# A change to a kernel

A Trainium2 kernel in raw Bass. Each change is traced through the code before it is run; then its result is given, and at the end why.

## The inputs

The reference program's inputs, by name, type and shape:

~~~text
x: float32 [2, 2048, 512]
ctx_1024: float32 [2, 77, 512]
mask_1x1xSxS2_ik0: int32 [1, 1, 2048, 77]
L0_attn_W_in: float32 [512, 2048]
L0_attn_b_in: float32 [2048]
L0_attn_W_xproj: float32 [1024, 32]
L0_attn_b_xproj: float32 [32]
L0_attn_W_dt: float32 [1024, 1024]
L0_attn_b_dt: float32 [1024]
L0_attn_W_out: float32 [1024, 512]
L0_attn_b_out: float32 [512]
L0_attn_A_log: float32 [1024, 16]
L0_attn_D_param: float32 [1024]
L0_xattn_wq_w: float32 [512, 512]
L0_xattn_wq_b: float32 [512]
L0_xattn_wk_w: float32 [512, 512]
L0_xattn_wk_b: float32 [512]
L0_xattn_wv_w: float32 [512, 512]
L0_xattn_wv_b: float32 [512]
L0_xattn_wo_w: float32 [512, 512]
L0_xattn_wo_b: float32 [512]
L0_ffn_W1: float32 [512, 2048]
L0_ffn_b1: float32 [2048]
L0_ffn_quantum_phases: float32 [2048]
L0_ffn_quantum_weights_real: float32 [2048]
L0_ffn_quantum_weights_imag: float32 [2048]
L0_ffn_W2: float32 [2048, 512]
L0_ffn_b2: float32 [512]
~~~

## The kernel

This version passes the check below. Parts that the changes do not touch are left out, as marked.

~~~python
import math
from contextlib import ExitStack
import concourse.bass as bass
from concourse import mybir
FP32 = mybir.dt.float32
FP16 = mybir.dt.float16
INT32 = mybir.dt.int32
ALU = mybir.AluOpType
ACT = mybir.ActivationFunctionType
AXIS_X = mybir.AxisListType.X
P = 128
BATCH, SEQ, D = 2, 2048, 512
TOKENS = BATCH * SEQ
KD = D // P
INNER, NSTATE = 1024, 16
NJ = INNER // P
CTX = 77
HEADS = 16
DK = D // HEADS
# ... lines 20 to 22 left out
CHUNKS = TOKENS // TC
# ... lines 24 to 26 left out
UNSCALE = 1.0 / W_SCALE
# ... lines 28 to 31 left out
TS = 512
NC = TOKENS // TS
PER_SEQ = SEQ // TS
QUADS = 4
PAIRS = NJ * 8
TOTAL = NC * PAIRS
H_GROUPS = 4
SUMS_BEHIND = 5
OUT_TILES = 16
W_OUT_AT, OUT_AT = 15, 24
def pieces_before(n):
    return n * (NJ * 3 + 1) + (2 if n else 0)
class Plan:
    def __init__(self, n):
        self.n = n
        self.base = max(n - 1, 0) * PAIRS
# ... lines 48 to 61 left out
        at, places = start, {}
        for name in self.order:
            long = name in ("dt4", "dt5", "dt6", "dt7") and 2 <= n < NC - 1 or name == "dt3" and 3 <= n < NC - 1
            count = 2 if name[0] in "uz" else 4 if long else 3
            places[name] = tuple(range(at, at + count))
            at += count
# ... lines 68 to 73 left out
class OutTile:
    def __init__(self, i):
        at = OUT_AT + i // 2 * 5 + i % 2 * 3
        self.pieces = {at + n: ks for n, ks in enumerate(((0, 4), (4, NJ)) if i % 2 else ((0, 3), (3, 6), (6, NJ)))}
        self.first, self.last = at, max(self.pieces)
OUTS = [OutTile(i) for i in range(OUT_TILES)]
def k_range(kn, places, place):
    cuts = {1: (0, kn), 2: (0, kn // 2, kn), 3: (0, 3, 6, kn), 4: (0, 2, 4, 6, kn)}[len(places)]
    i = places.index(place)
    return cuts[i], cuts[i + 1]
PLANS = [Plan(n) for n in range(NC)]
def producing(pair):
    c = pair // PAIRS
    return [(plan, pair - plan.base) for plan in PLANS[c:c + 2]]
def selective_scan_phase(nc, a):
    with ExitStack() as ctx:
        def sb(name, shape, dt=FP32):
            return ctx.enter_context(nc.sbuf_tensor(name, shape, dt))
        def ps(name, shape):
            return ctx.enter_context(nc.psum_tensor(name, shape, FP32))
        def sem(name):
            return ctx.enter_context(nc.semaphore(name))
# ... lines 96 to 100 left out
        w_xp = [sb(f"w_xp_{n}", [P, NJ, 2 * NSTATE], FP16) for n in ("high", "low")]
        b_in = sb("b_in", [P, 2 * NJ])
        b_dt = sb("b_dt", [P, NJ])
        b_xp = sb("b_xp", [2 * NSTATE, 1])
        d_skip = sb("d_skip", [P, NJ])
        decay = sb("decay", [P, NJ * NSTATE])
        carry = sb("carry", [P, NJ * NSTATE])
        zero = sb("zero", [P, 1])
        spread = sb("spread", [P, QUADS, P], FP16)
        gather = sb("gather", [P, QUADS, 32])
        spread_bc = sb("spread_bc", [2 * NSTATE, 2, P])
        x_t = sb("x_t", [P, 2, TS])
        x16 = [sb(f"x_{n}", [P, KD, TS], FP16) for n in ("high", "low")]
        u = sb("u", [P, NJ, TS])
        u16 = [sb(f"u_{n}", [P, NJ, TS], FP16) for n in ("high", "low")]
        zs = sb("zs", [P, 2, TS])
        w_xp32 = zs[:, 0, 0:NJ * 2 * NSTATE].rearrange("p (k n) -> p k n", k=NJ)
        uz = sb("uz", [P, 2, 2, TS])
        soft = sb("soft", [P, 2, TS])
        dt = sb("dt", [P, 2, TS])
        dt16 = sb("dt16", [P, 2, NJ, TS], FP16)
        dtu16 = sb("dtu16", [P, 2, NJ, TS], FP16)
# ... lines 123 to 128 stand in the diff
        y_ps = ps("y_ps", [P, TS])
        pj = ps("pj", [P, TS])
        s_w = [sem(f"a_weights_{n}_loaded") for n in range(6)]
        s_wh, s_wl = sem("a_weights_high"), sem("a_weights_low")
        s_small, s_const, s_decay = sem("a_small_loaded"), sem("a_constants"), sem("a_decay_ready")
        s_x = [sem("a_x_first_half"), sem("a_x_second_half")]
        s_xh, s_xl = sem("a_x_high"), sem("a_x_low")
        s_pj, s_ev = sem("a_projected"), sem("a_evacuated")
        s_us, s_uh, s_ul, s_uout = sem("a_u_silu"), sem("a_u_high"), sem("a_u_low"), sem("a_u_stored")
        s_zs, s_zout = sem("a_z_silu"), sem("a_z_stored")
        s_sexp, s_soft, s_dt, s_dtu = sem("a_soft_exp"), sem("a_soft_ln"), sem("a_dt_ready"), sem("a_dtu_ready")
        s_dhi, s_dlo = sem("a_dt_high"), sem("a_dt_low")
# ... lines 141 to 146 stand in the diff
        s_yout = [sem("a_y_stored_even"), sem("a_y_stored_odd")]
        s_wor, s_woh, s_wol = (sem(f"a_w_out_{n}") for n in ("loaded", "high", "low"))
        s_bcst, s_brep, s_crep = sem("a_bc_stored"), sem("a_b_replicated"), sem("a_c_replicated")
        s_yraw = [sem(f"a_y_tile_loaded_{g}") for g in range(4)]
        s_yh, s_yl, s_op, s_oe = sem("a_y_high"), sem("a_y_low"), sem("a_out_projected"), sem("a_out_evacuated")
        s_first = sem("a_first_rows_loaded")
        s_fb = sem("a_first_bias_added")
        s_ost = [sem("a_out_stored_even"), sem("a_out_stored_odd")]
# ... lines 155 to 158 left out
        stages = (h[:, 0, :, :], h[:, 1, :, :],
                  dt16[:, :, :, :].rearrange("p s j t -> p (s j t)").bitcast(FP32),
                  dtu16[:, :, :, :].rearrange("p s j t -> p (s j t)").bitcast(FP32),
                  h[:, 2, :, :], uz[:, :, :, :].rearrange("p s w t -> p (s w) t"))
        pieces = []
        for n, (name, cols) in enumerate((("w_in", slice(0, 512)), ("w_in", slice(512, 1024)),
                                          ("w_dt", slice(0, 512)), ("w_dt", slice(512, 1024)),
                                          ("w_in", slice(1024, 1536)), ("w_in", slice(1536, 2048)))):
            w, kn = (w_in, KD) if name == "w_in" else (w_dt, NJ)
            where = (slice(None), slice(None), cols)
# ... lines 169 to 178 stand in the diff
            def next_x(n, part):
                sp.wait_ge(s_xl, 2 * n + part)
                load_x(n, part, x_t)
            def store_u(n, part):
                sp.wait_ge(s_uh, 2 * n + part + 1)
                sp.dma_start(a["u_t"].rearrange("(j p) t -> p j t", p=P)[:, 4 * part:4 * part + 4, n * TS:(n + 1) * TS],
                             u[:, 4 * part:4 * part + 4, :]).then_inc(s_uout, 16)
            def store_z(n, pair):
                sp.wait_ge(s_zs, 4 * n + pair + 1)
                sp.dma_start(a["z_t"].rearrange("(j p) t -> p j t", p=P)[:, 2 * pair:2 * pair + 2, n * TS:(n + 1) * TS],
                             zs[:, :, :]).then_inc(s_zout, 16)
            def load_u(c, j):
# ... lines 191 to 194 left out
                sp.dma_start(uz[:, n % 2, 0, :], a["u_t"][j * P:(j + 1) * P, c * TS:(c + 1) * TS]).then_inc(s_ux[n % 2], 16)
            def load_z(c, j):
# ... lines 197 to 200 left out
                sp.dma_start(uz[:, n % 2, 1, :], a["z_t"][j * P:(j + 1) * P, c * TS:(c + 1) * TS]).then_inc(s_zx[n % 2], 16)
            def store_y(n):
                c, j = n // NJ, n % NJ
                sp.wait_ge(s_y, n + 1)
                sp.dma_start(a["y_t"][j * P:(j + 1) * P, c * TS:(c + 1) * TS], uz[:, n % 2, 1, :]).then_inc(s_yout[n % 2], 16)
            def replicate_bc(n):
# ... lines 207 to 209 left out
                if n >= 2:
                    sp.wait_ge(s_m1, (n - 1) * PAIRS)
                    sp.wait_ge(s_hc, (n - 1) * PAIRS)
                for w, (dst, done) in enumerate(((b_rep, s_brep), (c_rep, s_crep))):
                    for r in range(P // NSTATE):
                        sp.dma_start(dst[r * NSTATE:(r + 1) * NSTATE, n % 2, :], a["bc"][n, w * NSTATE:(w + 1) * NSTATE, :])\
                            .then_inc(done, 16)
# ... lines 217 to 223 left out
            sp.dma_start(decay[:, :], a["a_log"]).then_inc(s_small, 16)
# ... lines 225 to 243 left out
                store_y(1)
                load_u(0, 3)
                load_z(0, 3)
                store_z(0, 3)
                next_x(1, 1)
                store_y(2)
            def step(c, j):
# ... lines 251 to 256 stand in the diff
                    next_x(c + 1, 0)
                if j == 1:
                    store_z(c, 2)
                if j == 2:
                    store_z(c, 3)
                if more or j == 0:
                    store_y(c * NJ + j - 1)
                if more:
                    if j == 6:
                        replicate_bc(c + 1)
                    if j == 2:
                        next_x(c + 1, 1)
                    if j == 4:
                        store_u(c + 1, 0)
                    if j == 5:
# ... lines 272 to 277 stand in the diff
                    sp.wait_ge(s_wol, i + 1)
                else:
                    sp.wait_ge(s_yl, 2 * (i - 3))
                for r in range(2):
                    sp.dma_start(w_out_raw[:, 2 * g + r, :].rearrange("p (q t) -> p q t", q=4),
                                 a["y_t"].rearrange("(j p) t -> p j t", p=P)[:, 4 * r:4 * r + 4, i * P:(i + 1) * P])\
                        .then_inc(s_yraw[g], 16)
            def store_out_tile(i):
                sp.wait_ge(s_oe, i + 1)
                sp.dma_start(a["o"][i * P:(i + 1) * P, :], zs[:, i % 2, :]).then_inc(s_ost[i % 2], 16)
            def last_chunk(s):
                if s == OUT_AT - 2:
                    sp.wait_ge(s_pj, pieces_before(NC))
                    sp.wait_ge(s_dtu, NC * NJ)
                    sp.wait_ge(s_uout, 16 * 2 * NC)
# ... lines 293 to 296 left out
                    sp.wait_ge(s_xl, 2 * NC)
# ... lines 298 to 310 left out
            for c in range(NC):
                for j in range(4 if c == 0 else 0, NJ):
                    step(c, j)
                    if c == NC - 2 and j == 6:
                        sp.wait_ge(s_pj, PLANS[NC - 1].index("u7") + 1)
                        sp.dma_start(w_out_raw, a["w_out"].rearrange("(k p) n -> p k n", p=P)).then_inc(s_wor, 16)
                    if c == NC - 1:
# ... lines 318 to 323 left out
            store_y(NC * NJ - 1)
            for q in range(2):
                sp.wait_ge(s_yout[q], 16 * NC * NJ // 2)
        @block.tensor
        def _(pe):
            def rep_dt(pair):
                c, j, p = place(pair)
                n = c * NJ + j
# ... lines 332 to 344 stand in the diff
                    pe.wait_ge(s_dlo, c * NJ + j + 1)
                if pair >= 1:
                    pe.wait_ge(s_m1, pair)
                for s in range(2):
                    for o in range(2):
                        i = 2 * (p % 2) + o
                        last = nc.tensor.matmul(u_ps[:, o, :], spread[32 * i:32 * i + 32, p // 2, :],
                                                dtu16[32 * i:32 * i + 32, s, j, :], start=(s == 0), stop=(s == 1))
                last.then_inc(s_du, 1)
            def sums(g):
                c, j, q = g // 32, g % 32 // 4, g % 4
                if g < TOTAL // 2 - 1:
# ... lines 357 to 364 left out
                for i in range(4):
                    last = nc.tensor.matmul(y_ps[32 * i:32 * i + 32, :], gather[:, q, :], h[:, g % H_GROUPS, i, :],
# ... lines 367 to 374 left out
            def project(plan, name, w, col, x, k0, k1, kn, dst, width=P, free=None):
# ... lines 376 to 378 left out
                for k in range(k0, k1):
                    last = split_product(nc, dst, [part[:, k, col:col + width] for part in w],
# ... lines 381 to 386 left out
            def produce(plan, s):
# ... lines 388 to 402 left out
                if s in plan.bc:
                    pe.wait_ge(s_ul, 2 * n + 1 + min(plan.bc.index(s), 1))
                    project(plan, "bc", w_xp, 0, u16, *k_range(NJ, plan.bc, s), NJ, pj[0:2 * NSTATE, :], 2 * NSTATE)
            def keep_awake():
                pe.wait_ge(s_ev, pieces_before(NC))
                for k in range(6):
                    nc.tensor.matmul(pj[:, :], w_out[0][:, 0, 0:P], w_out[0][:, 0, :], start=True, stop=True)
            def out_piece(i, s):
                out = OUTS[i]
                k0, k1 = out.pieces[s]
                if s == out.first:
                    if i == 0:
                        pe.wait_ge(s_ev, pieces_before(NC))
# ... lines 416 to 421 left out
                for k in range(k0, k1):
                    tokens = slice(k % 4 * P, k % 4 * P + P)
# ... lines 424 to 434 left out
            for t in range(NJ):
                if t % 4 == 0:
                    pe.wait_ge(s_wl, 1 + t // 4)
                dst = r_ps[:, t, :] if t < 4 else u_ps[:, t - 4, :] if t < 6 else y_ps[:, :] if t == 6 else pj[:, :]
# ... lines 439 to 442 left out
            dt0_ps, bc_ps = r_ps[:, 0, :], r_ps[0:2 * NSTATE, 1, :]
            half = NJ // 2
            pe.wait_ge(s_ul, 1)
            pe.wait_ge(s_wl, 4)
            project(first, "dt0", w_dt, 0, u16, 0, half, NJ, dt0_ps, free=1)
            project(first, "bc", w_xp, 0, u16, 0, half, NJ, bc_ps, 2 * NSTATE, free=2)
            pe.wait_ge(s_ul, 2)
            project(first, "dt0", w_dt, 0, u16, half, NJ, NJ, dt0_ps)
            project(first, "bc", w_xp, 0, u16, half, NJ, NJ, bc_ps, 2 * NSTATE)
            project(first, "dt1", w_dt, P, u16, 0, half, NJ, pj[:, :], free=NJ)
# ... lines 453 to 461 stand in the diff
                if pair + 2 < TOTAL:
                    rep_dtu(pair + 2)
                for plan, s in producing(pair):
                    produce(plan, s)
                s = pair - (NC - 1) * PAIRS
                if PLANS[-1].dt[-1][-1] - PAIRS < s < OUT_AT:
                    if s == PLANS[-1].dt[-1][-1] - PAIRS + 1:
# ... lines 469 to 475 left out
                if pair + 2 < TOTAL:
                    rep_dt(pair + 2)
            sums(TOTAL // 2 - 2)
            sums(TOTAL // 2 - 1)
        @block.scalar
        def _(act):
# ... lines 482 to 488 left out
            def weights_high(n):
                act.wait_ge(s_w[n], 16)
                nc.scalar.activation(pieces[n][2], pieces[n][0], ACT.Copy, scale=W_SCALE).then_inc(s_wh, 1)
            def evacuate_u(plan, t):
# ... lines 493 to 497 left out
                nc.scalar.activation(u[:, t, :], pj[:, :], ACT.Identity, bias=b_in[:, t:t + 1], scale=UNSCALE)\
                    .then_inc(s_ev, 1)
            def silu_u(plan, t):
                tiles = slice(t - 1, t + 1)
# ... lines 502 to 504 left out
            def u_high(n, part):
                tiles = slice(4 * part, 4 * part + 4)
# ... lines 507 to 512 left out
            def evacuate_z(plan, t):
# ... lines 514 to 517 left out
                nc.scalar.activation(zs[:, t % 2, :], pj[:, :], ACT.Identity, bias=b_in[:, NJ + t:NJ + t + 1],
                                     scale=UNSCALE).then_inc(s_ev, 1)
# ... lines 520 to 523 left out
            def evacuate_bc(plan, src):
                act.wait_ge(s_pj, plan.index("bc") + 1)
                if plan.n >= 2:
                    act.wait_ge(s_bcst, 16 * (plan.n - 1))
                nc.scalar.activation(bc[:, :], src, ACT.Identity, bias=b_xp[:, 0:1], scale=UNSCALE).then_inc(s_ev, 1)
            def evacuate_b(plan, src):
                act.wait_ge(s_pj, plan.index("B") + 1)
                nc.scalar.activation(b_rep[:, 0, :], src, ACT.Copy).then_inc(s_ev, 1)
            def evacuate_c(plan, src):
                act.wait_ge(s_pj, plan.index("C") + 1)
# ... lines 534 to 539 stand in the diff
                nc.scalar.activation(dt[:, g % 2, :], src, ACT.Relu, bias=b_dt[:, t:t + 1], scale=UNSCALE)
                nc.scalar.activation(soft[:, g % 2, :], src, ACT.Abs, bias=b_dt[:, t:t + 1], scale=UNSCALE)\
                    .then_inc(s_ev, 1)
            def softplus(plan, t):
                g = plan.n * NJ + t
                act.wait_ge(s_ev, plan.index(f"dt{t}") + 1)
                nc.scalar.activation(soft[:, g % 2, :], soft[:, g % 2, :], ACT.Exp, scale=-1.0).then_inc(s_sexp, 1)
                act.wait_ge(s_sexp, g + 1)
                nc.scalar.activation(soft[:, g % 2, :], soft[:, g % 2, :], ACT.Ln, bias=1.0).then_inc(s_soft, 1)
            def dt_high(plan, t):
# ... lines 550 to 552 left out
                    act.wait_ge(s_wl, 6)
                if n:
                    act.wait_ge(s_rep, (n - 1) * PAIRS + 8 * t + 8)
                    act.wait_ge(s_du, (n - 1) * PAIRS + 8 * t + 8)
                nc.scalar.activation(dt16[:, 0, t, :], dt[:, g % 2, :], ACT.Copy)
                nc.scalar.activation(dtu16[:, 0, t, :], soft[:, g % 2, :], ACT.Copy).then_inc(s_dhi, 1)
            def exps(pair):
                c, j, p = place(pair)
# ... lines 561 to 571 stand in the diff
            def skip(n):
                act.wait_ge(s_ux[n % 2], 16 * (n // 2 + 1))
                nc.scalar.activation(uz[:, n % 2, 0, :], uz[:, n % 2, 0, :], ACT.Copy,
                                     scale=d_skip[:, n % NJ:n % NJ + 1]).then_inc(s_skip, 1)
            def before_exps(plan, s):
                for t in range(NJ):
                    if plan.n and s == plan.u[t][-1]:
                        evacuate_u(plan, t)
# ... lines 580 to 583 left out
                if plan.bc and s == plan.bc[-1]:
                    evacuate_bc(plan, pj[0:2 * NSTATE, :])
# ... lines 586 to 601 left out
            def w_out_high(q):
                if q == 0:
                    act.wait_ge(s_wor, 16)
                    act.wait_ge(s_pj, PLANS[NC - 1].index("z7") + 1)
                rows = slice(2 * q, 2 * q + 2)
                nc.scalar.activation(w_out[0][:, rows, :], w_out_raw[:, rows, :], ACT.Copy, scale=W_SCALE).then_inc(s_woh, 1)
            def y_high(i):
                g = i % 4
                if i == 0:
                    act.wait_ge(s_pj, pieces_before(NC))
# ... lines 612 to 615 left out
            def evacuate_out(i):
                act.wait_ge(s_op, i + 1)
                if i == 2:
                    act.wait_ge(s_zout, 16 * 4 * NC)
                if i >= 4:
                    act.wait_ge(s_ost[i % 2], 16 * (i // 2 - 1))
                nc.scalar.activation(zs[:, i % 2, :], pj[:, :], ACT.Copy, scale=UNSCALE).then_inc(s_oe, 1)
            first = PLANS[0]
            def evacuate_first_u(t):
                act.wait_ge(s_pj, t + 1)
                src = r_ps[:, t, :] if t < 4 else u_ps[:, t - 4, :] if t < 6 else y_ps[:, :] if t == 6 else pj[:, :]
                nc.scalar.activation(u[:, t, :], src, ACT.Silu, bias=b_in[:, t:t + 1], scale=UNSCALE).then_inc(s_ev, 1)
# ... lines 628 to 632 left out
            nc.scalar.activation(w_xp[0][:, :, :], w_xp32[:, :, :], ACT.Copy, scale=W_SCALE).then_inc(s_wh, 1)
            nc.scalar.activation(decay[:, :], decay[:, :], ACT.Exp).then_inc(s_decay, 1)
# ... lines 635 to 645 left out
            evacuate_dt(first, 0, r_ps[:, 0, :])
            softplus(first, 0)
            evacuate_bc(first, r_ps[0:2 * NSTATE, 1, :])
            dt_high(first, 0)
            evacuate_b(first, r_ps[:, 2, :])
            evacuate_c(first, r_ps[:, 3, :])
            act.wait_ge(s_decay, 2)
            exps(0)
            exps(1)
            weights_high(5)
            for pair in range(TOTAL):
                for plan, s in producing(pair):
                    before_exps(plan, s)
                s = pair - (NC - 1) * PAIRS
                for i in range(2, OUT_TILES):
                    if s == OUTS[i].last:
# ... lines 662 to 668 stand in the diff
                    after_exps(plan, q)
                if W_OUT_AT <= s < W_OUT_AT + 4:
                    w_out_high(s - W_OUT_AT)
                for i in range(OUT_TILES):
                    if s == OUTS[i].first - 2:
                        y_high(i)
        @block.vector
        def _(dve):
            def weights_low(high, stage, low, n):
                dve.wait_ge(s_wh, n + 1)
                nc.vector.scalar_tensor_tensor(low, stage, W_SCALE, high, ALU.mult, ALU.subtract).then_inc(s_wl, 1)
            def dbu(pair):
                c, j, p = place(pair)
# ... lines 682 to 685 left out
                elif pair % PAIRS == 0:
                    dve.wait_ge(s_brep, 16 * (P // NSTATE) * c)
                if g >= H_GROUPS:
                    dve.wait_ge(s_sum, g - H_GROUPS + 1)
                o = 2 * (pair % 2)
                nc.vector.tensor_tensor(h[:, g % H_GROUPS, o:o + 2, :], u_ps[:, :, :],
                                        b_rep[:, c % 2:c % 2 + 1, :].broadcast_to([P, 2, TS]), ALU.mult).then_inc(s_m1, 1)
            def scans(pair):
                c, j, p = place(pair)
# ... lines 695 to 707 stand in the diff
                nc.vector.tensor_tensor(uz[:, n % 2, 1, :], y_ps[:, :], uz[:, n % 2, 1, :], ALU.mult).then_inc(s_y, 1)
            def w_out_low(q):
                dve.wait_ge(s_woh, q + 1)
                rows = slice(2 * q, 2 * q + 2)
                nc.vector.scalar_tensor_tensor(w_out[1][:, rows, :], w_out_raw[:, rows, :], W_SCALE, w_out[0][:, rows, :],
                                               ALU.mult, ALU.subtract).then_inc(s_wol, 1)
            def x0_tile(i):
                dve.wait_ge(s_op, i + 1)
                if i == 0:
                    dve.wait_ge(s_first, 32)
                nc.vector.scalar_tensor_tensor(a["x0"][:, i, :], pj[:, :], UNSCALE, a["x0"][:, i, :], ALU.mult, ALU.add)\
# ... lines 719 to 725 left out
            nc.vector.tensor_scalar(decay[:, :], decay[:, :], -1.0, None, ALU.mult).then_inc(s_decay, 1)
# ... lines 727 to 733 left out
            nc.vector.tensor_tensor(dt[:, 0, :], dt[:, 0, :], soft[:, 0, :], ALU.add).then_inc(s_dt, 1)
            dve.wait_ge(s_dt, 1)
            nc.vector.tensor_tensor(soft[:, 0, :], dt[:, 0, :], u[:, 0, :], ALU.mult).then_inc(s_dtu, 1)
            dve.wait_ge(s_dhi, 1)
            nc.vector.tensor_tensor(dt16[:, 1, 0, :], dt[:, 0, :], dt16[:, 0, 0, :], ALU.subtract)
# ... lines 739 to 741 left out
            for pair in range(TOTAL):
                if pair + 1 < TOTAL:
# ... lines 744 to 747 left out
                s = pair - (NC - 1) * PAIRS
# ... lines 749 to 758 left out
            dve.wait_ge(s_carry, TOTAL)
            rows = h[:, (TOTAL - 1) // 2 % H_GROUPS, 2:4, :]
            nc.vector.tensor_tensor(rows, rows, c_rep[:, (NC - 1) % 2:(NC - 1) % 2 + 1, :].broadcast_to([P, 2, TS]), ALU.mult)\
                .then_inc(s_hl, 1)
            gate(NC * NJ - 1)
        @block.gpsimd
        def _(pool):
            def x_low(n, part):
                pool.wait_ge(s_xh, 2 * n + part + 1)
                ks = slice(2 * part, 2 * part + 2)
                nc.gpsimd.tensor_tensor(x16[1][:, ks, :], x_t[:, :, :], x16[0][:, ks, :], ALU.subtract).then_inc(s_xl, 1)
            def u_low(n, part, t0, t1):
                pool.wait_ge(s_uh, 2 * n + part + 1)
                tiles = slice(4 * part + t0, 4 * part + t1)
# ... lines 773 to 775 left out
            def dt_and_dtu(plan, t):
                g = plan.n * NJ + t
                pool.wait_ge(s_soft, g + 1)
                nc.gpsimd.tensor_tensor(dt[:, g % 2, :], dt[:, g % 2, :], soft[:, g % 2, :], ALU.add).then_inc(s_dt, 1)
                pool.wait_ge(s_dt, g + 1)
                pool.wait_ge(s_uh, 2 * plan.n + t // 4 + 1)
                nc.gpsimd.tensor_tensor(soft[:, g % 2, :], dt[:, g % 2, :], u[:, t, :], ALU.mult).then_inc(s_dtu, 1)
            def dt_low(plan, t):
                g = plan.n * NJ + t
                pool.wait_ge(s_dhi, g + 1)
                nc.gpsimd.tensor_tensor(dt16[:, 1, t, :], dt[:, g % 2, :], dt16[:, 0, t, :], ALU.subtract)
                nc.gpsimd.tensor_tensor(dtu16[:, 1, t, :], soft[:, g % 2, :], dtu16[:, 0, t, :], ALU.subtract)\
                    .then_inc(s_dlo, 1)
            def weigh(pair):
                c, j, p = place(pair)
                pool.wait_ge(s_carry, pair + 1)
                if pair == 0:
                    pool.wait_ge(s_ev, PLANS[0].index("C") + 1)
                elif pair % PAIRS == 0:
                    pool.wait_ge(s_crep, 16 * (P // NSTATE) * c)
                o = 2 * (pair % 2)
# ... lines 797 to 802 stand in the diff
                    if n and s == plan.x[part] + 1:
                        x_low(n, part)
                    if n and s == plan.u_high[part] + 1:
                        u_low(n, part, 0, 2)
                    if n and s == plan.u_high[part] + 2:
                        u_low(n, part, 2, 4)
                for t in range(NJ):
                    if n == 0 and t == 0:
# ... lines 811 to 821 left out
            nc.gpsimd.memset(zero[:, :], 0.0).then_inc(s_const, 1)
            nc.gpsimd.memset(spread[:, :, :], 0.0).then_inc(s_const, 1)
            x_low(0, 0)
            for i in range(4):
                pool.wait_ge(s_const, 2 + i)
                nc.gpsimd.affine_select(out=spread[:, :, :], in_=spread[:, :, :], compare_op=ALU.not_equal, fill=1.0,
                                        base=-32 * i, pattern=[[-8, QUADS], [-1, 8], [0, NSTATE]], channel_multiplier=1)\
# ... lines 829 to 831 left out
            nc.gpsimd.affine_select(out=spread_bc[:, :, :], in_=spread_bc[:, :, :], compare_op=ALU.not_equal, fill=1.0,
                                    base=0, pattern=[[-NSTATE, 2], [0, 8], [-1, NSTATE]], channel_multiplier=1)\
# ... lines 834 to 837 left out
            nc.gpsimd.affine_select(out=gather[:, :, :], in_=gather[:, :, :], compare_op=ALU.is_ge, fill=0.0,
                                    base=0, pattern=[[P, QUADS], [-NSTATE, 32]], channel_multiplier=1).then_inc(s_const, 1)
            pool.wait_ge(s_const, 10)
            nc.gpsimd.affine_select(out=gather[:, :, :], in_=gather[:, :, :], compare_op=ALU.is_ge, fill=0.0,
                                    base=NSTATE - 1, pattern=[[-P, QUADS], [NSTATE, 32]], channel_multiplier=-1)\
                .then_inc(s_const, 1)
            nc.gpsimd.memset(a["ident"][:, :], 0.0).then_inc(a["s_ident"], 1)
            pool.wait_ge(a["s_ident"], 1)
            nc.gpsimd.affine_select(out=a["ident"][:, :], in_=a["ident"][:, :], compare_op=ALU.not_equal, fill=1.0,
                                    base=0, pattern=[[-1, P]], channel_multiplier=1).then_inc(a["s_ident"], 1)
            pool.wait_ge(s_dt, 1)
            pool.wait_ge(s_dtu, 1)
            pool.wait_ge(s_dlo, 1)
# ... lines 851 to 856 stand in the diff
                for i in range(OUT_TILES):
                    for r in range(2):
                        if s == OUTS[i].first - 2 + r:
                            y_low(i, r)
                if s == OUT_AT:
                    pool.wait_ge(s_pj, pieces_before(NC))
                    nc.gpsimd.memset(a["kv_inputs"][-1], 1.0).then_inc(a["s_ones"], 1)
                if s == OUT_AT - 2:
                    pool.wait_ge(s_xl, 2 * NC)
# ... lines 866 to 873 left out
TWO_PI = 2.0 * math.pi
# ... lines 875 to 877 left out
def attention_ffn_phase(nc, a):
    with ExitStack() as ctx:
        def sb(name, shape, dt=FP32):
            return ctx.enter_context(nc.sbuf_tensor(name, shape, dt))
        def ps(name, shape):
            return ctx.enter_context(nc.psum_tensor(name, shape, FP32))
        def sem(name):
            return ctx.enter_context(nc.semaphore(name))
        ident = a["ident"]
        w_out = sb("w_out", [P, 2, NJ, D], FP16)
        w_q = sb("w_q", [P, 2, KD, D], FP16)
        w_o = sb("w_o", [P, 2, KD, D], FP16)
# ... lines 890 to 892 left out
        rows = sb("rows", [P, 3, D])
# ... lines 894 to 903 left out
        y16 = sb("y16", [P, 2, NJ, TC], FP16)
# ... lines 905 to 908 left out
        xa16 = sb("xa16", [P, 2, KD, TC], FP16)
        q_t = sb("q_t", [P, KD, TC])
        x2_16 = sb("x2_16", [P, 2, KD, TC], FP16)
# ... lines 912 to 922 left out
        act16 = sb("act16", [P, 2, NF, TC], FP16)
# ... lines 924 to 998 left out
        def _(sp):
# ... lines 1000 to 1012 left out
            def store_projection(i, src):
                sp.wait_ge(s_oe, i + 1)
                load(a["o"].rearrange("(t p) d -> p t d", p=P)[:, EARLY_OUT * NT + i:EARLY_OUT * NT + i + 1, :],
                     src.unsqueeze(1), s_ost)
# ... lines 1017 to 1023 left out
            def first():
# ... lines 1025 to 1030 left out
                for n, name in enumerate(("b_out", "b_o", "b_2")):
                    load(rows[:, n, :], a[name].broadcast_to([P, D]), s_rows)
# ... lines 1033 to 1083 left out
        def _(pe):
            mm = nc.tensor.matmul
            def transposes(src, dst, done):
# ... lines 1087 to 1089 left out
                last.then_inc(done, 1)
# ... lines 1091 to 1135 left out
            def values(batch, ks, bias):
# ... lines 1137 to 1139 left out
                if bias:
# ... lines 1141 to 1161 left out
            def scores(c, t, batch, lanes, ops):
# ... lines 1163 to 1170 left out
                for i in range(HU):
                    for lane in lanes:
                        rows_of = slice(lane * DK, (lane + 1) * DK)
# ... lines 1174 to 1298 left out
        def _(act):
            def weights_high(n):
# ... lines 1301 to 1309 left out
                nc.scalar.activation(pieces[n][2], pieces[n][0], ACT.Copy, scale=W_SCALE).then_inc(s_whi, 1)
            def deviation(n, i, count):
                act.wait_ge(s_mv[n], count)
                nc.scalar.activation(std[:, i, :], mv[:, i, :, 1], ACT.Sqrt, bias=eps[:, 0:1]).then_inc(s_sd[n], 1)
# ... lines 1314 to 1323 left out
            def queries_out(c, tiles):
                for t in tiles:
# ... lines 1326 to 1329 left out
                    nc.scalar.activation(q_t[:, t, :], sps_by_k[:, t, :], ACT.Identity, bias=b_q[:, t:t + 1],
                                         scale=UNSCALE * DK ** -0.5).then_inc(s_q, 1)
# ... lines 1332 to 1338 left out
            def out_evacuated(i, psum):
# ... lines 1340 to 1342 left out
                nc.scalar.activation(o_out[:, :] if i < OPS_FIRST * NT else out_ring[i % NT], psum[:, i % NT, :], ACT.Copy,
                                     scale=UNSCALE).then_inc(s_oe, 1)
            def ring_stored(m):
                act.wait_ge(s_ost, (m + 1) * NT * 16)
            def keys_out():
                act.wait_ge(s_kvp, 1)
                for t in range(KD):
                    last = nc.scalar.activation(k_t[:, :, t, :], keys_psum(t).rearrange("p (b n) -> p b n", b=BATCH),
                                                ACT.Identity, bias=a["b_k"][:, t:t + 1])
# ... lines 1352 to 1356 left out
            def hid_out(b, n):
                act.wait_ge(s_actl, b * NU + max(n - 2, 0))
                act.wait_ge(s_hp, b * NF + 2 * n + 2)
                for i in range(2):
                    f = 2 * n + i
                    nc.scalar.activation(arg[:, n % 3, i, :], fps[:, n % 2, i, :], ACT.Identity,
                                         bias=turns[:, f:f + 1], scale=UNSCALE * 0.1 / TWO_PI)
                for i in range(2):
                    f = 2 * n + i
                    last = nc.scalar.activation(hid[:, n % 3, i, :], fps[:, n % 2, i, :], ACT.Identity,
                                                bias=b_1[:, f:f + 1], scale=UNSCALE)
                last.then_inc(s_h, 1)
            def sine(b, n):
                act.wait_ge(s_fr, b * NU + n + 1)
                nc.scalar.activation(arg[:, n % 3, :, :], arg[:, n % 3, :, :], ACT.Sin, scale=6.283185).then_inc(s_sin, 1)
# ... lines 1372 to 1376 left out
            def exps(c, t):
                act.wait_ge(s_sma, c * NT * 2 + 2 * t + 2)
                nc.scalar.activation(pr[:, t, :, :], pr[:, t, :, :], ACT.Exp).then_inc(s_pexp, 1)
# ... lines 1380 to 1386 left out
            def values_high(c, t):
# ... lines 1388 to 1390 left out
                tokens = slice(t * P, (t + 1) * P)
                nc.scalar.activation(xa16[:, 0, :, tokens], tr_of_tile[:, t, :, :], ACT.Copy).then_inc(s_av, 1)
            def first():
# ... lines 1394 to 1422 left out
                nc.scalar.activation(tmp[:, 0:2, :], tmp[:, 0:2, :], ACT.Sin, scale=6.283185).then_inc(s_par, 1)
# ... lines 1424 to 1518 left out
        def _(dve):
# ... lines 1520 to 1524 left out
            def weights_low(n):
# ... lines 1526 to 1529 left out
                nc.vector.scalar_tensor_tensor(pieces[n][3], pieces[n][0], W_SCALE, pieces[n][2], ALU.mult, ALU.subtract)\
                    .then_inc(s_wlo, 1)
            def low_of(src, dst, high_done, count, done):
                dve.wait_ge(high_done, count)
                nc.vector.tensor_tensor(dst[:, 1, :, :], src, dst[:, 0, :, :], ALU.subtract).then_inc(done, 1)
            def residual_wo(c, par, t):
# ... lines 1536 to 1540 left out
                nc.vector.scalar_tensor_tensor(x2[:, par, t, :], sps[:, t, :], UNSCALE, x1[:, par, t, :], ALU.mult, ALU.add)\
                    .then_inc(s_rwo, 1)
            def residual_w2(d, par):
                dve.wait_ge(s_xb2, d + 1)
                for t in range(NT):
                    dve.wait_ge(s_w2, d * NT + t + 1)
                    nc.vector.scalar_tensor_tensor(x2[:, par, t, :], nat[:, t, :], UNSCALE, x2[:, par, t, :], ALU.mult, ALU.add)\
# ... lines 1548 to 1560 left out
            def normalize(n, i, c, x, into=None):
# ... lines 1562 to 1564 left out
                for t in range(NT):
                    nc.vector.tensor_scalar((x if into is None else into)[:, t, :], x[:, t, :], mv[:, i, t, 0:1], rstd[:, i, t:t + 1],
                                            ALU.subtract, ALU.mult).then_inc(s_x[n], 1)
            def fraction(b, n):
                dve.wait_ge(s_h, b * NU + n + 1)
                nc.vector.tensor_scalar(whole[:, n % 2, :, :], arg[:, n % 3, :, :], ROUND, ROUND, ALU.add, ALU.subtract)\
# ... lines 1571 to 1574 left out
            def mix(b, n):
                dve.wait_ge(s_sin, b * NU + n + 1)
                for i in range(2):
                    f = 2 * n + i
                    nc.vector.scalar_tensor_tensor(hid[:, n % 3, i, :], arg[:, n % 3, i, :], gain[:, f:f + 1],
                                                   hid[:, n % 3, i, :], ALU.mult, ALU.add).then_inc(s_mix, 1)
# ... lines 1581 to 1584 left out
            def mask(c):
                dve.wait_ge(s_mask, (c + 1) * 16)
                nc.vector.tensor_scalar(cap[:, :, :], mask_i[:, :, :], 0.0, KEPT, ALU.not_equal, ALU.mult).then_inc(s_cap, 1)
                dve.wait_ge(s_cap, c * 2 + 1)
                nc.vector.tensor_scalar(cap[:, :, :], cap[:, :, :], MASKED, None, ALU.add).then_inc(s_cap, 1)
            def masked(c, t, lanes):
                for lane in lanes:
# ... lines 1592 to 1595 left out
                    nc.vector.tensor_tensor(pr[:, t, HU * lane:HU * (lane + 1), :],
                                            sps[:, unit % 2, 0:HU * CTX].rearrange("p (h k) -> p h k", k=CTX),
                                            cap[:, t:t + 1, :].broadcast_to([P, HU, CTX]), ALU.min).then_inc(s_sc, 1)
# ... lines 1599 to 1601 left out
            def less_maximum(c, t):
                dve.wait_ge(s_sma, c * NT * 2 + 2 * t + 1)
                nc.vector.tensor_tensor(pr[:, t, :, :], pr[:, t, :, :],
                                        smax[:, t, :].unsqueeze(2).broadcast_to([P, HEADS, CTX]), ALU.subtract)\
                    .then_inc(s_sma, 1)
            def exp_sums(c, t):
                dve.wait_ge(s_pexp, c * NT + t + 1)
                nc.vector.tensor_reduce(ssum[:, t, :], pr[:, t, :, :], AXIS_X, ALU.add).then_inc(s_ss, 1)
            def probabilities(c, t):
# ... lines 1611 to 1613 left out
                nc.vector.tensor_tensor(pr[:, t, :, :], pr[:, t, :, :],
                                        sinv[:, t, :].unsqueeze(2).broadcast_to([P, HEADS, CTX]), ALU.mult).then_inc(s_pn, 1)
            def values_low(c, t):
                dve.wait_ge(s_av, c * NT + t + 1)
                tokens = slice(t * P, (t + 1) * P)
                nc.vector.tensor_tensor(xa16[:, 1, :, tokens], tr_of_tile[:, t, :, :], xa16[:, 0, :, tokens], ALU.subtract)\
                    .then_inc(s_avl, 1)
            def first():
# ... lines 1622 to 1627 left out
                nc.vector.tensor_scalar(b_q[:, :], b_q[:, :], DK ** -0.5, None, ALU.mult).then_inc(s_bq, 1)
# ... lines 1629 to 1644 left out
                link(nc.vector.tensor_scalar(tmp[:, 2, :], theta[:, :], 1.0 / TWO_PI, ROUND, ALU.mult, ALU.add))
                link(nc.vector.tensor_scalar(tmp[:, 2, :], tmp[:, 2, :], ROUND, None, ALU.subtract))
                link(nc.vector.scalar_tensor_tensor(theta[:, :], tmp[:, 2, :], -6.28125, theta[:, :], ALU.mult, ALU.add))
                link(nc.vector.scalar_tensor_tensor(theta[:, :], tmp[:, 2, :], -(TWO_PI - 6.28125), theta[:, :], ALU.mult, ALU.add))
                link(nc.vector.tensor_scalar(turns[:, :], theta[:, :], 1.0 / TWO_PI, None, ALU.mult))
                link(nc.vector.tensor_scalar(tmp[:, 0, :], turns[:, :], 0.25, None, ALU.add))
                link(nc.vector.tensor_copy(tmp[:, 1, :], turns[:, :]))
                for i in range(2):
                    link(nc.vector.tensor_scalar(tmp[:, 2, :], tmp[:, i, :], ROUND, ROUND, ALU.add, ALU.subtract))
# ... lines 1654 to 1657 left out
                link(nc.vector.scalar_tensor_tensor(turns[:, :], b_1[:, :], 0.1 / TWO_PI, turns[:, :], ALU.mult, ALU.add))
# ... lines 1659 to 1664 left out
                link(nc.vector.tensor_tensor(tmp[:, 0, :], tmp[:, 0, :], w_re[:, :], ALU.mult))
                link(nc.vector.tensor_tensor(tmp[:, 1, :], tmp[:, 1, :], w_im[:, :], ALU.mult))
                link(nc.vector.tensor_tensor(tmp[:, 0, :], tmp[:, 0, :], tmp[:, 1, :], ALU.add))
                link(nc.vector.tensor_scalar(tmp[:, 0, :], tmp[:, 0, :], 0.1, None, ALU.mult))
                nc.vector.tensor_tensor(gain[:, :], tmp[:, 0, :], w_im[:, :], ALU.mult).then_inc(s_parv, 1)
# ... lines 1670 to 1778 left out
        def _(pool):
            def row(n):
                return rows[:, n:n + 1, :].broadcast_to([P, NT, D])
            def o_bias(c):
                pool.wait_ge(s_oin, c * 16)
                nc.gpsimd.tensor_tensor(o_in[:, :, :], o_in[:, :, :], row(0), ALU.add).then_inc(s_ob, 1)
            def x1_sum(c, par):
                pool.wait_ge(s_ob, c)
                pool.wait_ge(s_xin, c * 16)
                nc.gpsimd.tensor_tensor(x1[:, par, :, :], x1[:, par, :, :], o_in[:, :, :], ALU.add).then_inc(s_x1, 1)
            def x1_bias(c, par):
                pool.wait_ge(s_x1tp, c + 1)
                nc.gpsimd.tensor_tensor(x1[:, par, :, :], x1[:, par, :, :], row(1), ALU.add).then_inc(s_xb1, 1)
            def x2_bias(b, par):
                pool.wait_ge(s_x2tp, b + 1)
                nc.gpsimd.tensor_tensor(x2[:, par, :, :], x2[:, par, :, :], row(2), ALU.add).then_inc(s_xb2, 1)
# ... lines 1795 to 1828 left out
def program(nc, a):
    with ExitStack() as ctx:
        def sb(name, shape, dt=FP32):
            return ctx.enter_context(nc.sbuf_tensor(name, shape, dt))
        region = sb("region", [P, 8 * 2 * 2048], FP16)
# ... lines 1834 to 1858 left out
def kernel(**inputs):
# ... lines 1860 to 1866 left out
    x = arr("x").reshape(TOKENS, D)
    arrays = {
# ... lines 1869 to 1875 left out
        "a_log": arr("L0_attn_A_log").reshape(NJ, 4, 4, 8, NSTATE).transpose(3, 4, 0, 2, 1).reshape(P, NJ * NSTATE), "d_param": columns(arr("L0_attn_D_param")),
# ... lines 1877 to 1881 left out
        "w_1": arr("L0_ffn_W1"), "b_1": columns(arr("L0_ffn_b1")),
        "theta": columns(arr("L0_ffn_quantum_phases")),
        "w_re": columns(arr("L0_ffn_quantum_weights_real")), "w_im": columns(arr("L0_ffn_quantum_weights_imag")),
        "w_2": arr("L0_ffn_W2"), "b_2": arr("L0_ffn_b2").reshape(1, -1),
    }
    nc = bacc.Bacc("TRN2", target_bir_lowering=False, num_devices=1)
    aps, sent = {}, {}
    for name, value in arrays.items():
# ... lines 1890 to 1895 stand in the diff
    aps["y_t"] = nc.dram_tensor("y_t_dram", (INNER, TOKENS), FP32, kind="Internal").ap()
    aps["out"] = nc.dram_tensor("result", (TOKENS, D), FP32, kind="ExternalOutput").ap()
    program(nc, aps)
    r = run_bass_kernel_spmd(nc, [sent], core_ids=[0])
    return r.results[0]["result"].reshape(BATCH, SEQ, D)
~~~

## The check

Each version is built for the chip and then run in the instruction-level simulator with its race detector on. The run must end, and the outputs must be finite and agree with the reference within bounds. A version can fail by a data race, a semaphore race, a deadlock, NaN or inf, wrong values, a read of memory that it has not written, or a refusal by the build. The simulator fills memory that was never written with NaN and refuses most reads of bytes that still belong to an earlier tile.

## Change 1, to the kernel above

~~~diff
--- before.py
+++ after.py
@@ -123,6 +123,7 @@
         bc = sb("bc", [2 * NSTATE, TS])
         b_rep = sb("b_rep", [P, 2, TS])
         c_rep = sb("c_rep", [P, 2, TS])
+        joint = sb("joint", [P, NJ, 2, 2, QUADS])
         h = sb("h", [P, H_GROUPS, 4, TS])
         r_ps = ps("r_ps", [P, 4, TS])
         u_ps = ps("u_ps", [P, 2, TS])
@@ -141,6 +142,9 @@
         s_rep, s_du = sem("a_dt_spread"), sem("a_dtu_spread")
         s_da, s_m1, s_scan, s_carry = sem("a_da_ready"), sem("a_dbu_ready"), sem("a_scanned"), sem("a_carry_saved")
         s_hl = sem("a_last_hc_ready")
+        s_joint, s_jst = sem("a_joint_column_ready"), sem("a_joint_dt_stored")
+        s_jld = [sem("a_joint_dt_loaded_even"), sem("a_joint_dt_loaded_odd")]
+        s_jmul, s_jexp = sem("a_joint_dt_scaled"), sem("a_joint_decay_ready")
         s_hc, s_sum, s_y, s_skip = sem("a_hc_ready"), sem("a_summed"), sem("a_y_ready"), sem("a_skip_ready")
         s_ux = [sem("a_u_reloaded_even"), sem("a_u_reloaded_odd")]
         s_zx = [sem("a_z_reloaded_even"), sem("a_z_reloaded_odd")]
@@ -169,10 +173,29 @@
             stage = stages[n] if kn == KD else stages[n].rearrange("p (k n) -> p k n", k=kn)
             pieces.append((stage, a[name].rearrange("(k p) n -> p k n", p=P)[where], w[0][where], w[1][where]))
         x_stages = (x_t, soft)
+        no_decay = zero[:, :].bitcast(FP16)[:, 0:1]
         def place(pair):
             return pair // PAIRS, pair % PAIRS // 8, pair % 8
+        def continued(n):
+            return n % PER_SEQ != 0
+        def joints_before(n):
+            return n - (n + PER_SEQ - 1) // PER_SEQ
         @block.sync
         def _(sp):
+            def joint_dt(n, t):
+                if n >= NC or not continued(n):
+                    return
+                done = joints_before(n) * NJ + t
+                sp.wait_ge(s_dt, n * NJ + t + 1)
+                sp.dma_start(a["dt_first"][n, t, :].rearrange("(c r) -> r c", c=8),
+                             dt[:, (n * NJ + t) % 2, 0:1], allow_slow_non_contiguous=True).then_inc(s_jst, 16)
+                sp.wait_ge(s_jst, 16 * (done + 1))
+                if done >= 2:
+                    sp.wait_ge(s_jld[t % 2], 16 * (done // 2))
+                if done >= NJ:
+                    sp.wait_ge(s_joint, (done - NJ + 1) * 8)
+                sp.dma_start(joint[:, t, :, :, :].rearrange("p h o q -> p (h o q)"), a["dt_first"][n, t, :].rearrange("(c r) -> c r", c=8).unsqueeze(1)
+                             .broadcast_to([8, NSTATE, 16])).then_inc(s_jld[t % 2], 16)
             def load_x(n, part, stage):
                 sp.dma_start(stage[:, :, :], a["x_t"].rearrange("(k p) t -> p k t", p=P)
                              [:, 2 * part:2 * part + 2, n * TS:(n + 1) * TS]).then_inc(s_x[part], 16)
@@ -251,6 +274,12 @@
                 more = c + 1 < NC
                 load_u(c, j)
                 load_z(c, j)
+                if j == 7:
+                    joint_dt(c + 1, 0)
+                if j == 1:
+                    joint_dt(c, 3)
+                if j == 2 and c == 1:
+                    joint_dt(c, 4)
                 if j == 6 and more:
                     store_z(c + 1, 0)
                 if j == 0 and more:
@@ -272,6 +301,16 @@
                         store_u(c + 1, 1)
                     if j == 7:
                         store_z(c + 1, 1)
+                        joint_dt(c + 1, 1)
+                if j == 0:
+                    joint_dt(c, 2)
+                if j == 1 and c != 1:
+                    joint_dt(c, 4)
+                if j == 2:
+                    joint_dt(c, 5)
+                if j == 3:
+                    joint_dt(c, 6)
+                    joint_dt(c, 7)
             def load_y_tile(i):
                 g = i % 4
                 if i < 4:
@@ -332,13 +371,16 @@
                 if p == 0:
                     pe.wait_ge(s_dlo, n + 1)
                 if pair >= 2:
-                    pe.wait_ge(s_scan, 2 * pair - 2)
+                    pe.wait_ge(s_scan, pair - 1)
                 for s in range(2):
                     for o in range(2):
                         i = 2 * (p % 2) + o
-                        last = nc.tensor.matmul(r_ps[:, 2 * (pair % 2) + o, :], spread[32 * i:32 * i + 32, p // 2, :],
-                                                dt16[32 * i:32 * i + 32, s, j, :], start=(s == 0), stop=(s == 1))
+                        last = nc.tensor.matmul(r_ps[:, 2 * (pair % 2) + o, o:TS], spread[32 * i:32 * i + 32, p // 2, :],
+                                                dt16[32 * i:32 * i + 32, s, j, o:TS], start=(s == 0), stop=(s == 1))
                 last.then_inc(s_rep, 1)
+            def joint_decay_zero(bank):
+                rows = slice(32 * bank, 32 * bank + 32)
+                nc.tensor.matmul(r_ps[:, bank, 0:1], spread[rows, 0, :], no_decay[rows, :], start=True, stop=True)
             def rep_dtu(pair):
                 c, j, p = place(pair)
                 if p == 0:
@@ -453,9 +495,11 @@
             pe.wait_ge(s_const, 8)
             for w in range(2):
                 spread_state(first, w, r_ps[:, 2 + w, :])
+            joint_decay_zero(1)
             rep_dt(0)
             rep_dtu(0)
             pe.wait_ge(s_ev, first.index("C") + 1)
+            joint_decay_zero(3)
             rep_dt(1)
             rep_dtu(1)
             for pair in range(TOTAL):
@@ -534,6 +578,9 @@
                 nc.scalar.activation(c_rep[:, 0, :], src, ACT.Copy).then_inc(s_ev, 1)
             def evacuate_dt(plan, t, src=pj[:, :]):
                 g = plan.n * NJ + t
+                n = (g - 2) // NJ
+                if g >= 2 and continued(n):
+                    act.wait_ge(s_jst, 16 * (joints_before(n) * NJ + (g - 2) % NJ + 1))
                 act.wait_ge(s_pj, plan.index(f"dt{t}") + 1)
                 if g >= 2:
                     act.wait_ge(s_dlo, g - 1)
@@ -561,11 +608,27 @@
                 act.wait_ge(s_rep, pair + 1)
                 for o in range(2):
                     col = j * NSTATE + 2 * p + o
-                    bank = r_ps[:, 2 * (pair % 2) + o, :]
+                    bank = r_ps[:, 2 * (pair % 2) + o, o:TS]
                     nc.scalar.activation(bank, bank, ACT.Exp, scale=decay[:, col:col + 1]).then_inc(s_da, 1)
+            def joint_decay(pair):
+                c, j, p = place(pair)
+                if continued(c) and p == 0:
+                    act.wait_ge(s_jmul, joints_before(c) * NJ + j + 1)
+                    nc.scalar.activation(joint[:, j, :, 1, :], joint[:, j, :, 1, :], ACT.Exp).then_inc(s_jexp, 1)
+            def joint_column(pair):
+                c, j, p = place(pair)
+                if continued(c):
+                    if p == 0:
+                        act.wait_ge(s_jexp, joints_before(c) * NJ + j + 1)
+                    act.wait_ge(s_m1, pair + 1)
+                    act.wait_ge(s_carry, pair - PAIRS + 1)
+                    col = j * NSTATE + 2 * p + 1
+                    at = h[:, pair // 2 % H_GROUPS, 2 * (pair % 2) + 1, 0:1]
+                    nc.scalar.activation(at, joint[:, j, p % 2, 1, p // 2:p // 2 + 1], ACT.Identity, bias=at, scale=carry[:, col:col + 1])\
+                        .then_inc(s_joint, 1)
             def save_carry(pair):
                 c, j, p = place(pair)
-                act.wait_ge(s_scan, 2 * pair + 2)
+                act.wait_ge(s_scan, pair + 1)
                 o = 2 * (pair % 2)
                 nc.scalar.activation(carry[:, j * NSTATE + 2 * p:j * NSTATE + 2 * p + 2],
                                      h[:, pair // 2 % H_GROUPS, o:o + 2, TS - 1], ACT.Copy).then_inc(s_carry, 1)
@@ -662,7 +725,9 @@
                         evacuate_out(i)
                 save_carry(pair)
                 if pair + 2 < TOTAL:
+                    joint_decay(pair + 2)
                     exps(pair + 2)
+                    joint_column(pair + 2)
                 if pair % 8 == 3:
                     skip(pair // 8)
                 for plan, q in producing(pair):
@@ -695,13 +760,15 @@
                 dve.wait_ge(s_m1, pair + 1)
                 if c % PER_SEQ:
                     dve.wait_ge(s_carry, pair - PAIRS + 1)
-                for o in range(2):
-                    col = j * NSTATE + 2 * p + o
-                    dve.wait_ge(s_da, 2 * pair + o + 1)
-                    row = h[:, pair // 2 % H_GROUPS, 2 * (pair % 2) + o, :]
-                    start = carry[:, col:col + 1] if c % PER_SEQ else zero[:, 0:1]
-                    nc.vector.tensor_tensor_scan(row, r_ps[:, 2 * (pair % 2) + o, :], row, start, ALU.mult, ALU.add)\
-                        .then_inc(s_scan, 1)
+                dve.wait_ge(s_da, 2 * pair + 2)
+                if continued(c):
+                    dve.wait_ge(s_joint, joints_before(c) * PAIRS + pair % PAIRS + 1)
+                o = 2 * (pair % 2)
+                col = j * NSTATE + 2 * p
+                rows = h[:, pair // 2 % H_GROUPS, o:o + 2, :].rearrange("p o t -> p (o t)")
+                start = carry[:, col:col + 1] if continued(c) else zero[:, 0:1]
+                nc.vector.tensor_tensor_scan(rows, r_ps[:, o:o + 2, :].rearrange("p o t -> p (o t)"), rows, start,
+                                             ALU.mult, ALU.add).then_inc(s_scan, 1)
             def gate(n):
                 dve.wait_ge(s_sum, 4 * n + 4)
                 dve.wait_ge(s_zx[n % 2], 16 * (n // 2 + 1))
@@ -797,6 +864,12 @@
                 rows = h[:, pair // 2 % H_GROUPS, o:o + 2, :]
                 nc.gpsimd.tensor_tensor(rows, rows, c_rep[:, c % 2:c % 2 + 1, :].broadcast_to([P, 2, TS]), ALU.mult)\
                     .then_inc(s_hc, 1)
+            def joint_dt_scaled(pair):
+                c, j, p = place(pair)
+                if continued(c) and p == 0:
+                    pool.wait_ge(s_jld[j % 2], 16 * ((joints_before(c) * NJ + j) // 2 + 1))
+                    odd = decay[:, j * NSTATE:(j + 1) * NSTATE].rearrange("p (q h o) -> p h q o", q=QUADS, h=2)[:, :, :, 1]
+                    nc.gpsimd.tensor_tensor(joint[:, j, :, 1, :], joint[:, j, :, 1, :], odd, ALU.mult).then_inc(s_jmul, 1)
             def produce(plan, s):
                 n = plan.n
                 for part in range(2):
@@ -851,6 +924,8 @@
             for pair in range(TOTAL):
                 if pair < TOTAL - 1:
                     weigh(pair)
+                if pair + 5 < TOTAL:
+                    joint_dt_scaled(pair + 5)
                 for plan, s in producing(pair):
                     produce(plan, s)
                 s = pair - (NC - 1) * PAIRS
@@ -1890,6 +1965,7 @@
         sent[f"dram_{name}"] = np.ascontiguousarray(value)
         aps[name] = nc.dram_tensor(f"dram_{name}", value.shape, mybir.dt.from_np(value.dtype), kind="ExternalInput").ap()
     aps["bc"] = nc.dram_tensor("bc_dram", (TOKENS // 512, 2 * NSTATE, 512), FP32, kind="Internal").ap()
+    aps["dt_first"] = nc.dram_tensor("dt_first_dram", (TOKENS // 512, NJ, P), FP32, kind="Internal").ap()
     aps["u_t"] = nc.dram_tensor("u_t_dram", (INNER, TOKENS), FP32, kind="Internal").ap()
     aps["z_t"] = nc.dram_tensor("z_t_dram", (INNER, TOKENS), FP32, kind="Internal").ap()
     aps["o"] = nc.dram_tensor("o_dram", (TOKENS, D), FP32, kind="Internal").ap()
~~~

### Trace

1. Hunks in order.
 - New SBUF `joint` [P,8,2,2,4] fp32, 512 B per partition.
 - Six semaphores: `s_joint`, `s_jst`, `s_jld` even and odd, `s_jmul`, `s_jexp`.
 - Helpers `no_decay`, `continued`, `joints_before`. SP `joint_dt` takes column 0 of `dt` through DRAM `dt_first` into `joint`.
 - `step` gains calls at j = 7, 0, 1, 2, 3.
 - `rep_dt` waits `pair - 1` and writes `o:TS`. `joint_decay_zero` writes column 0 of banks 1 and 3.
 - `evacuate_dt` waits `s_jst`. `exps` covers `o:TS`. ACT gains `joint_decay` and `joint_column`. `save_carry` waits `pair + 1`.
 - `scans` becomes one scan over 1024 elements.
 - Pool gains `joint_dt_scaled`, run five pairs ahead.
 - DRAM `dt_first` [8,8,128] is declared.

2. Arithmetic of the joined scan. Element 512 of the chain is row 1, column 0. Its factor is `r_ps[:, odd, 0]` = 0, so the state there is 0·state + h. With `start` zero (c = 0, 4) that h is plain dbu, the right first value. For a continued chunk, `joint_column` computes joint·carry + at, with `col = j * NSTATE + 2 * p + 1`, so h already holds exp(dt·decay)·carry + dbu. Correct in both cases.

3. Does the zero in banks 1 and 3 survive? `rep_dt` writes columns 1 to 511 with `start=(s == 0)`. The Trainium skill's PSUM page says a first matmul clears bits over the bank but not data, so column 0 keeps 0. `exps` writes `o:TS` only. Nothing printed writes column 0 of those banks later; the output products go to `pj`.

4. First write of that zero. `joint_decay_zero(1)` follows the `spread_state` calls, which consume the evacuated `bc`; bank 1 held `bc_ps`. The wait inside `spread_state` is left out, but `bc` must be evacuated before its product. Bank 3 held C and is zeroed after `pe.wait_ge(s_ev, first.index("C") + 1)`. `spread` and `zero` are complete at `s_const` 8. Row tiles: bank 1 uses rows 32:64, and pair 0 with o = 1 has i = 1, also 32:64. Bank 3 uses 96:128, and pair 1 with o = 1 has i = 3. In each of these two banks `joint_decay_zero` and `rep_dt` use one row tile.

5. Legality. `zero` [P,1] fp32 bitcast gives [P,2] fp16, sliced to [32,1]. The moving operand from column 1 starts at 2 bytes, element-aligned for fp16. The PSUM writes are 4-byte at offset 4. The scan has one PSUM tensor and one SBUF tensor. `rearrange("p o t -> p (o t)")` merges contiguous rows in `h` and `r_ps`. The growth of 512 B is small.

6. Channel layout. `spread` maps channel 32i+8q+r to partition 16r+n. The store `"(c r) -> r c"` with c = 8 gives a [16,8] view, so dt channel 8r'+c lands at address 16c+r', where r' = 4i+q. The load views [8,16], repeats 16 times and fills partition 16c+n with r' = (h o q) = 8h+4o+q. With i = 2h+o this is the needed channel. `odd` takes column 4q+2h+1, which equals 2p+1 for q = p//2 and h = p%2. The values match. The DMA shapes [16,8] against [128,1], and [128,16] against [8,16,16], agree in element count only; no printed line tells whether the builder takes that.

7. Semaphore counts. `joints_before` gives 0,1,2 for n = 1,2,3 and 3,4,5 for 5,6,7. SP issues t in order: 0 and 1 in step(c-1,7), 2 in step(c,0), 3 and 4 in step 1 (4 in step 2 for c = 1), 5 in step 2, 6 and 7 in step 3. `s_jst` is waited at 16·(done+1) after every store, so one transfer is in flight. For `s_jld[t % 2]`, done = 9 waits 64, and four odd loads (1,3,5,7) precede it. Each parity has one in flight, and no partial increments mix.

8. Reuse of bytes. `joint[:, t]` is reloaded after `s_joint` ≥ (done-7)·8; done = 8 waits 8, all eight columns of t = 0. The earlier Pool and ACT accesses sit behind that chain. `dt[:, g % 2, 0]` is overwritten by `evacuate_dt` g+2, which waits the matching `s_jst`: g = 10 with n = 1 waits 16, the first store. `dt_first` is read after its own store's wait. `decay` on Pool is ordered through `s_carry`, since ACT waits `s_decay` 2 before any exps.

9. `h` and `carry`. `joint_column` waits `s_m1` pair+1, and the scan waits `s_joint` at `joints_before(c) * PAIRS + pair % PAIRS + 1`, one increment per pair. `save_carry` comes after the scan, hence after the carry's readers. `s_scan` is now one per pair: `rep_dt(pair)` needs scan pair-2, which is count pair-1, and `save_carry` uses pair+1. Every printed use is converted.

10. Does ACT deadlock with DVE? In ACT iteration p, `joint_column(p+2)` waits dbu(p+2). If the left-out DVE lines issue dbu one pair ahead, as `if pair + 1 < TOTAL` suggests, that comes at DVE iteration p+1, before scans(p+1). The inputs to scans(p) and scans(p+1) come from ACT iterations p-2 and p-1. dbu(p+2) needs `rep_dtu(p+2)`, PE iteration p, which waits `s_m1` p+2, already possible. `skip` lies after `joint_column`, but gate(n) needs sums through pair 8n+7, much later. `w_out_high` also lies after it; the DVE place of `w_out_low` is left out, so a stall there cannot be excluded.

11. Does SP deadlock? Step(c,7) waits dt0 of c+1, and Pool needs its load at pair 64(c+1)-5. The Plan order is left out. Placement follows the z stores: dt0 before `store_z(c + 1, 1)`, dt1 after it, dt3 before `store_z(c, 2)`. dt7 is evacuated only after dt5 is stored, which where `more` holds is behind `store_y(8c+1)`, whose gate falls near pair 20. `PLANS[-1].dt[-1][-1] - PAIRS < s < OUT_AT` with 24 puts the dt7 pieces before pair 23. ACT blocked at pair 20 would still leave DVE able to run through scans(21), so with a block there the gate would have a couple of pairs of slack. The special `c == 1` case follows the early plan, whose places are left out. No printed line closes a cycle.

12. Weighing. Counts, layout, banks and reuse close on printed lines. The riskiest new access is the scan's read of column 0 in banks 1 and 3, closed by `joint_decay_zero` ahead of `rep_dt` and the `s_rep`, `s_da` chain. The remaining risks are a slot cycle among SP, ACT and DVE through hidden plan places, then refusal of the reshaped DMAs. The forecast is a pass, with deadlock as the main alternative.

Verdict before the run: it passes the check (chance of passing: 71 in 100).

### Result

The version passed the check. It also gave the right result on a Trainium2 chip.

## Why change 1 passed

A near version failed with a data race:

~~~text
PsumBankConflict: PSUM bank conflict (core 0): PE WRITE(r_ps) and the earlier PE WRITE(r_ps) both use PSUM bank 1, partitions 0-31, and nothing orders them: the earlier instruction is PE instruction #159 and engine PE is only synchronized with PE instructions through #144. PSUM collision: two Tensor Engine matmuls from different row tiles (stationary operands at SBUF partitions 0 and 32, tiling mode 32x128) write the same PSUM bank quadrant (partitions 0-127 and 0-127) without ordering. The PE array runs different row tiles of one tiling mode concurrently; on trn2 this is NRT error 1004 (PSUM_COLLISION) at 4 or more fp32 columns per matmul and silently wrong sums at 1-2 columns.
[cut]
~~~

From that version to this one (the hunks that bear on the fault; 3 others are left out):

~~~diff
--- before.py
+++ after.py
@@ -173,5 +174,5 @@
             pieces.append((stage, a[name].rearrange("(k p) n -> p k n", p=P)[where], w[0][where], w[1][where]))
         x_stages = (x_t, soft)
-        no_decay = zero[0:32, :].bitcast(FP16)[:, 0:1]
+        no_decay = zero[:, :].bitcast(FP16)[:, 0:1]
         def place(pair):
             return pair // PAIRS, pair % PAIRS // 8, pair % 8
@@ -377,5 +380,6 @@
                 last.then_inc(s_rep, 1)
             def joint_decay_zero(bank):
-                nc.tensor.matmul(r_ps[:, bank, 0:1], spread[0:32, 0, :], no_decay, start=True, stop=True)
+                rows = slice(32 * bank, 32 * bank + 32)
+                nc.tensor.matmul(r_ps[:, bank, 0:1], spread[rows, 0, :], no_decay[rows, :], start=True, stop=True)
             def rep_dtu(pair):
                 c, j, p = place(pair)
~~~

The easiest place to break is the single-column zero that cuts the joined scan at element 512. `joint_decay_zero(1)` writes column 0 of bank 1, and `rep_dt(0)` comes next on PE, writing columns 1 to 511 of that bank. The columns are disjoint, but the Trainium skill's PSUM page and the message state the same rule: matmuls from different row tiles of one tiling mode may not write one bank quadrant unordered.

`rows = slice(32 * bank, 32 * bank + 32)` keeps it right. Bank 1 takes rows 32:64, which is `i = 1` for pair 0 with o = 1. Bank 3 takes rows 96:128, which is `i = 3` for pair 1. In `rep_dt` the bank always equals `i`, so `rep_dt` and `joint_decay_zero` use one row tile per bank.

The near version used `spread[0:32, 0, :]` and `zero[0:32, :]` for both banks. Its message gives bank 1 with stationary operands at partitions 0 and 32, likely `joint_decay_zero(1)` against `rep_dt(0)`, with PE synchronized only through #144. Bank 3 would pair rows 0 and 96; not run as a separate failure.

A later matmul with `start` leaves column 0's data, since only bits are cleared.

The trace in hindsight. Step 4 decided it: it compared row tiles on both banks and found 32:64 and 96:128 on each side, the very point where the near version fails. Step 3 supplied the bits-not-data rule. 

The pass settles step 6's doubt about the reshaped DMA views, and the doubts of steps 10 and 11 about a cycle in this program. Step 4 rested on a wait inside `spread_state` that is left out, step 10 on the left-out DVE loop, and step 11 on left-out plan places; its "couple of pairs of slack" was an estimate.

To carry over. When a small matmul is added beside others of its tiling mode in one PSUM bank quadrant, compare the start partitions of their stationary operands: different row tiles need an ordering even where the output columns are disjoint.
